# A change to a kernel

A Trainium2 kernel in raw Bass. Each change is traced through the code before it is run; then its result is given, and at the end why.

## The inputs

The reference program's inputs, by name, type and shape:

~~~text
x: float32 [2, 1024, 256]
ctx_1024: float32 [2, 154, 256]
mask_BxSxS2_fk1: float32 [2, 1024, 154]
mask_BxS_ff1: float32 [2, 1024]
mask_BxS2_ik0: int32 [2, 154]
g_xattn: float32 [2]
g_ffn: float32 [2]
L0_xattn_Wq: float32 [256, 256]
L0_xattn_bq: float32 [256]
L0_xattn_Wk: float32 [256, 256]
L0_xattn_bk: float32 [256]
L0_xattn_Wv: float32 [256, 256]
L0_xattn_bv: float32 [256]
L0_xattn_Wo: float32 [256, 256]
L0_xattn_bo: float32 [256]
L0_ffn_W_up: float32 [1024, 256]
L0_ffn_W_down: float32 [256, 1024]
L0_ffn_W_q: float32 [512, 256]
L0_ffn_keys: float32 [4, 64, 2, 64]
L0_ffn_down_embed: float32 [1024, 256]
L0_ffn_up_embed: float32 [1024, 256]
L1_xattn_Ws: float32 [256, 256]
L1_xattn_W: float32 [256, 256]
L1_xattn_w: float32 [256, 1]
L1_xattn_b: float32 [1, 256]
L1_xattn_Wcw: float32 [1, 256]
L1_xattn_bcw: float32 [1]
L1_xattn_Wcb: float32 [1, 256]
L1_xattn_bcb: float32 [1]
L1_ffn_router_w: float32 [8, 256]
L1_ffn_w1: float32 [8, 1024, 256]
L1_ffn_b1: float32 [8, 1024]
L1_ffn_w2: float32 [8, 256, 1024]
L1_ffn_b2: float32 [8, 256]
~~~

## The kernel

This version passes the check below. Parts that the changes do not touch are left out, as marked.

~~~python
from contextlib import ExitStack
import numpy as np
import concourse.bass as bass
from concourse import mybir
ALU = mybir.AluOpType
ACT = mybir.ActivationFunctionType
F32 = mybir.dt.float32
BF16 = mybir.dt.bfloat16
I32 = mybir.dt.int32
U32 = mybir.dt.uint32
AX = mybir.AxisListType
P = 128
B, S, D = 2, 1024, 256
M = 154
NT = B * S // P
NTB = S // P
DC = D // P
H, HD = 16, 16
HG = P // HD
MT = M - P
TQ = 4
FF = 1024
FC = FF // P
PH, NK, TOPK = 4, 64, 8
NE = 1024
NX = NE // NK
MASKED = -(2.0 ** 100)
FAR = 3.0e38
EPS = 1e-5
NTU = 4
UN = NTU * P
UNITS = NT // NTU
IT, TI = 4, 39
TR = 10
RI = 4 * TR
R = IT * RI
RING = 13
E = 8
MOE_TILES = 2 * B * S // P + E - 1
VW = 32
NEG = -1e30
def build(nc, t, out):
    ctx = ExitStack()
    with ctx:
        WORDS = 53200
        arena = ctx.enter_context(nc.sbuf_tensor("arena", [P, WORDS], F32))
        top = [0]
        def words(n, at=None):
            o = top[0] if at is None else at
            if at is None:
                top[0] += n
            assert o + n <= WORDS, (o, n)
            return arena[:, o:o + n]
        def sem(name):
            return ctx.enter_context(nc.semaphore(name))
# ... lines 56 to 74 left out
        before = words(P)
# ... lines 76 to 193 left out
        rho_d = nc.dram_tensor("rho_d", (UNITS, R, UN), F32, kind="Internal").ap()
        rows_d = nc.dram_tensor("rows_d", (MOE_TILES * P, D), F32, kind="Internal").ap()
        outs_d = nc.dram_tensor("outs_d", (MOE_TILES * P, D), F32, kind="Internal").ap()
        bias_d = nc.dram_tensor("bias_d", (3, E, FF + D), BF16, kind="Internal").ap()
        pa = ctx.enter_context(nc.psum_tensor("pa", [P, 4, 512], F32))
        pf = ctx.enter_context(nc.psum_tensor("pf", [P, 3, 512], F32))
        pr = ctx.enter_context(nc.psum_tensor("pr", [P, 512], F32))[:, :]
# ... lines 201 to 307 left out
        CONSTS = 19
        A_STEPS = 7
        F_STEPS = 21
        N_STEPS = 3
        G_STEPS = 2
        ORDER = [(r, c, j) for r in range(TR) for c in range(DC) for j in range(4) if 4 * r + j < TI]
        ROUND = len(ORDER)
        HALF = R // 2
        T = NT * E
        FUSED = [(4, 3, 0, 0, 0, 1, 1), (7, 1, 0, 3, 1, 1, 1), (8, 4, 1, 0, 1, 1, 1), (12, 2, 2, 0, 1, 1, 1),
# ... lines 318 to 341 left out
                for j in range(TQ):
                    dst = v_rest[MT * j:MT * j + MT, b, :, :].rearrange("p (q j) e -> p q j e", j=TQ)[:, :, j, :]
                    src = v_short[0:MT, b, :, :].rearrange("p (q j) e -> p q j e", j=TQ)[:, :, j, :]
                    sp.dma_start(dst, src).then_inc(v_rest_in, 16)
            sp.wait_ge(bias_split, 1)
            for k in range(3):
                sp.dma_start(bias_d[k].rearrange("e (q n) -> (e q) n", n=80), bias_part[k]).then_inc(bias_out, 16)
            sp.dma_start(rows_d.rearrange("(i p) d -> p i d", p=P),
                         zero_rows.unsqueeze(1).broadcast_to([P, MOE_TILES, D])).then_inc(zeroed, 16)
            def rho_round(u, it):
                sp.wait_ge(rho_ready, it + u * IT + 2)
                for j in range(4):
                    sp.dma_start(rho_d[u, bass.ds(it * RI + j * TR, TR), :], rho_rows[32 * j:32 * j + TR, :]).then_inc(rho_out, 16)
            def rho_load(u):
                sp.wait_ge(rho_out, 64 * IT * (u + 1) + 64)
                sp.dma_start(rho_back[u][0:HALF, :, :], rho_d[u].rearrange("(k p) n -> p k n", k=2)).then_inc(rho_in[u], 16)
            for u in range(UNITS):
                if u == UNITS - 1:
                    sp.wait_ge(feat_done, NT)
                    for e in range(E):
                        sp.dma_start(w1[:, e * DC * FF:(e + 1) * DC * FF], t["w1"][:, e * DC * FF:(e + 1) * DC * FF]).then_inc(experts_in, 16)
                        sp.dma_start(w2[:, e * FC * D:(e + 1) * FC * D], t["w2"][:, e * FC * D:(e + 1) * FC * D]).then_inc(experts_in, 16)
                with sp.Fori(0, IT) as it:
                    rho_round(u, it)
                rho_load(u)
            owner_i = owner[0:1, :].bitcast(I32)
            sp.wait_ge(bias_out, 48)
            sp.wait_ge(slots_ready, 1)
            sp.wait_ge(scattered, 16 * 2 * NT)
            def expert_of(m):
                at = owner_i[:, m:m + 1] if isinstance(m, int) else owner_i[:, bass.ds(m, 1)]
                return sp.value_load(at, min_val=0, max_val=E - 1)
            def load_rows(m):
                src = rows_d[m * P:m * P + P, :] if isinstance(m, int) else rows_d[bass.ds(m * P, P), :]
                sp.dma_start(row_in, src).then_inc(row_landed, 16)
            def load_bias_up(e):
                sp.dma_start(bias_up[0:3, :], bias_d[:, bass.ds(e, 1), 0:FF].rearrange("k e n -> k (e n)")).then_inc(bias_up_in, 16)
            def load_bias_y(e):
                sp.dma_start(bias_y[0:3, :], bias_d[:, bass.ds(e, 1), FF:FF + D].rearrange("k e n -> k (e n)")).then_inc(bias_y_in, 16)
            load_rows(0)
            load_bias_up(expert_of(0))
            load_bias_y(expert_of(0))
            sp.wait_ge(row_turned, 1)
            load_rows(1)
            sp.wait_ge(hid_made, 1)
            load_bias_up(expert_of(1))
            def expert_tile(m, ahead):
                if ahead >= 2:
                    sp.wait_ge(row_turned, m + 2)
                    load_rows(m + 2)
                    e2 = expert_of(m + 2)
                    sp.wait_ge(hid_made, m + 2)
                    load_bias_up(e2)
                sp.wait_ge(y_ready, m + 1)
                dst = outs_d[m * P:m * P + P, :] if isinstance(m, int) else outs_d[bass.ds(m * P, P), :]
                sp.dma_start(dst, row_out).then_inc(y_stored, 16)
                if ahead >= 1:
                    load_bias_y(expert_of(m + 1))
            with sp.Fori(0, MOE_TILES - 2) as m:
                expert_tile(m, 2)
            expert_tile(MOE_TILES - 2, 1)
            expert_tile(MOE_TILES - 1, 0)
            for n in range(0, NT, 4):
                sp.wait_ge(folded, 2 * (n + 4))
                sp.dma_start(out.rearrange("(i p) d -> p i d", p=P)[:, n:n + 4, :], x[:, n:n + 4, :]).then_inc(stored, 16)
            sp.wait_ge(stored, 16 * NT // 4)
        @block.gpsimd
        def _(pool):
            pool.memset(v_main[:, :, :, :], 0.0)
            pool.memset(v_short[:, :, :, :], 0.0)
            pool.memset(v_rest[:, :, :, :], 0.0)
            pool.memset(neg_half, -0.5)
            pool.memset(ones3, 1.0)
            pool.iota(steps128, [[P, NT]], base=0, channel_multiplier=0, allow_small_or_imprecise_dtypes=True)
            pool.iota(tile_no, [[1, MOE_TILES]], base=0, channel_multiplier=0, allow_small_or_imprecise_dtypes=True)
            pool.memset(zero_rows, 0.0)
            pool.iota(iota16, [[1, NX]], base=0, channel_multiplier=0,
                      allow_small_or_imprecise_dtypes=True).then_inc(ones_set, 1)
            def rstd_a(i):
                pool.wait_ge(a_var_ready, i + 1)
                nc.gpsimd.tensor_tensor(a_rstd, a_var, neg_half[:, 0:1], ALU.pow).then_inc(a_rstd_ready, 1)
            def rstd_f(i):
                pool.wait_ge(f_var_ready, i + 1)
                nc.gpsimd.tensor_tensor(f_rstd, f_var, neg_half[:, 0:1], ALU.pow).then_inc(f_rstd_ready, 1)
            def rstd_n(i):
                pool.wait_ge(n_var_ready, i + 1)
                nc.gpsimd.tensor_tensor(n_rstd, n_var, neg_half[:, 0:1], ALU.pow).then_inc(n_rstd_ready, 1)
            def front(i, one=True, two=True):
                if one:
                    rstd_f(i + 1)
                if two:
                    rstd_a(i + 2)
                rstd_n(i)
            rstd_a(0)
            rstd_f(0)
            rstd_a(1)
            with pool.Fori(0, NT - 2) as i:
                front(i)
            front(NT - 2, two=False)
            front(NT - 1, one=False, two=False)
            for u in range(UNITS):
                pool.wait_ge(var4_ready, u + 1)
                nc.gpsimd.tensor_tensor(rstd4, var4, neg_half, ALU.pow).then_inc(rstd4_ready, 1)
            pool.wait_ge(slots_ready, 1)
            pool.wait_ge(zeroed, 16)
            for n in range(NT):
                for k in range(2):
                    at = k * NT + n
                    pool.indirect_dma_start(out=rows_d, out_offset=bass.IndirectOffsetOnAxis(ap=slots[:, at:at + 1].bitcast(U32), axis=0),
                                            in_=rows4[n // NTU][:, n % NTU, :], in_offset=None).then_inc(scattered, 16)
            pool.wait_ge(scattered, 16 * 2 * NT)
            pool.wait_ge(y_stored, 16 * MOE_TILES + 16)
            for n in range(NT):
                for k in range(2):
                    at = k * NT + n
                    pool.indirect_dma_start(out=back[:, n, k, :], out_offset=None, in_=outs_d,
                                            in_offset=bass.IndirectOffsetOnAxis(ap=slots[:, at:at + 1].bitcast(U32), axis=0)).then_inc(gathered[n // 4], 16)
        @block.scalar
        def _(act):
            act.wait_ge(consts_in, 16 * CONSTS)
            nc.scalar.activation(gate[:, 4:8], gate[:, 0:4], ACT.Tanh).then_inc(gates_on, 1)
            def att_exp(i, g):
                act.wait_ge(shifted, i * 2 + g + 1)
                p = prob[:, g, :]
                nc.scalar.activation(p, p, ACT.Exp, scale=0.25).then_inc(exp_done, 1)
            def ffn_up(i):
                act.wait_ge(up_made, i + 1)
                nc.scalar.activation(up_act, pf_flat[:, 0:FF], ACT.Tanh, scale=0.5).then_inc(up_tanh, 1)
            def ffn_exp(i):
                act.wait_ge(e_in_ready, i + 1)
                nc.scalar.activation(e_in[:, :, :], e_in[:, :, :], ACT.Exp).then_inc(e_done, 1)
            def ffn_last(i):
                act.wait_ge(u_ready, i * 3 + 1)
                nc.scalar.activation(grid_rep, grid_b, ACT.Tanh, scale=0.5).then_inc(u_tanh, 1)
            def ffn_u(i, g):
                act.wait_ge(u_ready, i * 3 + g + 2)
                if g == 0:
                    act.wait_ge(down_made, i + 1)
                h = slice(g * 2 * NE, (g + 1) * 2 * NE)
                nc.scalar.activation(big2[:, h], big1[:, h], ACT.Tanh, scale=0.5).then_inc(u_tanh, 1)
            def tanh_rows(u, it, k0, k1):
                for k in range(k0, k1):
                    r, c, j = ORDER[k]
                    act.wait_ge(h_used, (it + u * IT) * ROUND + k + 1)
                    tt = it * TI + (u * NTU // NTB * M + 4 * r + j)
                    col = txt_bias[:, c, tt:tt + 1] if isinstance(tt, int) else txt_bias[:, c, bass.ds(tt, 1)]
                    nc.scalar.activation(ring[:, k % RING, :], feat_t[:, u, c, :], ACT.Tanh, bias=col).then_inc(h_ready, 1)
            def front(i, tanh=None, one=True):
                rows = (lambda k0, k1: tanh_rows(*tanh, k0, k1)) if tanh else (lambda k0, k1: None)
                ffn_exp(i)
                rows(0, 12)
                if one:
                    att_exp(i + 1, 0)
                rows(12, 16)
                ffn_up(i)
                rows(16, 32)
                if one:
                    att_exp(i + 1, 1)
                rows(32, 40)
                ffn_last(i)
                ffn_u(i, 0)
                ffn_u(i, 1)
                rows(40, ROUND)
            att_exp(0, 0)
            att_exp(0, 1)
            with act.Fori(0, NTU) as i:
                front(i)
            act.wait_ge(bias_out, 48)
            act.wait_ge(v_rest_in, 16 * TQ * B)
            for i0, n, u, it0, b, one, two in FUSED:
                act.wait_ge(feat_done, (u + 1) * NTU)
                with act.Fori(0, n) as k:
                    front(k + i0, tanh=(u, k + it0), one=one)
            act.wait_ge(feat_done, NT)
            def attend_exp(u):
                act.wait_ge(att1_in, u + 1)
                nc.scalar.activation(rho_t[:, :, :], rho_t[:, :, :], ACT.Exp).then_inc(att1_exp, 1)
            def attend_gates(u):
                act.wait_ge(gates_in, u + 1)
                nc.scalar.activation(gates3, gates3, ACT.Tanh).then_inc(gates_tanh, 1)
            for it in range(UNITS - 1):
                tanh_rows(UNITS - 1, it, 0, 16)
                attend_exp(it)
                tanh_rows(UNITS - 1, it, 16, 28)
                attend_gates(it)
                tanh_rows(UNITS - 1, it, 28, ROUND)
            tanh_rows(UNITS - 1, IT - 1, 0, ROUND)
            attend_exp(UNITS - 1)
            attend_gates(UNITS - 1)
            act.wait_ge(picks_in, 1)
            nc.scalar.activation(route[:, 0:T], route[:, 0:T], ACT.Exp).then_inc(picks_exp, 1)
            nc.scalar.preload_act_table(ACT.Gelu_apprx_tanh)
            with act.Fori(0, MOE_TILES) as m:
                act.wait_ge(hid_made, m + 1)
                nc.scalar.activation(hid, pa_flat[:, 0:FF], ACT.Gelu_apprx_tanh).then_inc(hid_ready, 1)
        @block.vector
        def _(dve):
            steps = [0]
            def link(ins):
                steps[0] += 1
                ins.then_inc(setup_step, 1)
                dve.wait_ge(setup_step, steps[0])
            dve.sem_inc(rho_ready, 1)
            dve.sem_inc(rho_out, 64)
            dve.sem_inc(y_stored, 16)
            dve.wait_ge(consts_in, 16 * CONSTS)
            nc.vector.tensor_copy(ident_bf, ident)
            dve.wait_ge(setup_mm, 1)
            for c in range(DC):
                nc.vector.memset(txt_bias[:, c, B * M:B * M + 2], 0.0)
                v = nc.vector.tensor_scalar(txt_bias[:, c, 0:B * M], pa[:, c, 0:B * M], b_txt[:, c:c + 1], None, ALU.add)
            link(v)
            dve.wait_ge(setup_mm, 2)
            for c in range(DC):
                v = nc.vector.tensor_scalar(k_t[:, c, :], pf[:, c, 0:B * M], bk[:, c:c + 1], None, ALU.add)
            link(v)
            for g in range(DC):
                for j in range(2):
                    v = nc.vector.tensor_scalar(k_blocks[:, :, g, j * M:(j + 1) * M], k_t[:, g, :].rearrange("p (b m) -> p b m", b=B),
                                                even_odd[:, j:j + 1], None, ALU.mult)
            dve.wait_ge(setup_mm, 3)
            dve.wait_ge(ones_set, 1)
            bv_h = bv.rearrange("p (h e) -> p h e", h=H)
            for b in range(B):
                nc.vector.memset(v_main[:, b, :, HD:HD + 1], 1.0)
                nc.vector.memset(v_short[0:MT, b, :, HD:HD + 1], 1.0)
                nc.vector.tensor_tensor(v_main[:, b, :, 0:HD], pa[:, 2 + b, 0:D].rearrange("p (h e) -> p h e", h=H),
                                        bv_h, ALU.add)
                v = nc.vector.tensor_tensor(v_short[0:MT, b, :, 0:HD],
                                            pa[0:MT, 2 + b, D:2 * D].rearrange("p (h e) -> p h e", h=H),
                                            bv_h[0:MT], ALU.add)
                v.then_inc(ones_set, 1)
            dve.wait_ge(gates_on, 1)
            nc.vector.tensor_scalar(gate[:, 6:7], gate[:, 6:7], 0.5, None, ALU.mult).then_inc(setup_done, 1)
            dve.wait_ge(setup_done, 1)
            link(nc.vector.tensor_copy(bias_part[0], bias_all))
            link(nc.vector.tensor_tensor(bias_left, bias_all, bias_part[0], ALU.subtract))
            link(nc.vector.tensor_copy(bias_part[1], bias_left))
            link(nc.vector.tensor_tensor(bias_left, bias_left, bias_part[1], ALU.subtract))
            nc.vector.tensor_copy(bias_part[2], bias_left).then_inc(bias_split, 1)
            nc.vector.memset(window[:, :, :], 0.0)
            nc.vector.memset(q_bias[:, :, :], -FAR)
            nc.vector.memset(gate_rows[:, :, :, :], 0.0)
            link(nc.vector.memset(ones, 1.0))
            for c in range(DC):
                nc.vector.tensor_copy(window[:, c, 31:32], w_rho[:, c:c + 1])
            dve.wait_ge(setup_mm, 4)
            for its, n in ((slice(0, IT - 1), TI), (slice(IT - 1, IT), M - (IT - 1) * TI)):
                n_it = its.stop - its.start
                for j in range(4):
                    nr = (n - j + 3) // 4
                    for b in range(B):
                        for src, dst in ((q_mask, q_bias), (gate_acc[0], gate_rows[:, 0]), (gate_acc[1], gate_rows[:, 1])):
                            t0 = b * M + its.start * TI
                            sv = src[:, t0:t0 + n_it * n].rearrange("p (i t) -> p i t", i=n_it)[:, :, j:4 * (nr - 1) + j + 1:4]
                            dv = dst[:, b, :].rearrange("p (i j r) -> p i j r", i=IT, j=4)[:, its, j, 0:nr]
                            if src is q_mask:
                                v = nc.vector.tensor_scalar(dv, sv, -NEG, NEG, ALU.mult, ALU.add)
                            else:
                                v = nc.vector.tensor_copy(dv, sv)
            link(v)
            dve.wait_ge(rows_in, 64)
            link(nc.vector.tensor_scalar(mask_bias, mask, 0.0, MASKED, ALU.is_equal, ALU.mult))
            nc.vector.memset(carrier, 0.0).then_inc(setup_read, 1)
            def att_link(i, n, ins, plain=False):
                ins.then_inc(a_step, 1)
                dve.wait_ge(a_step, i * A_STEPS + n)
                if plain:
                    nc.vector.memset(carrier, 0.0)
            def ffn_link(i, n, ins, plain=False):
                ins.then_inc(f_step, 1)
                dve.wait_ge(f_step, i * F_STEPS + n)
                if plain:
                    nc.vector.memset(carrier, 0.0)
            def first_link(i, n, ins, plain=False):
                ins.then_inc(g_step, 1)
                dve.wait_ge(g_step, i * G_STEPS + n)
                if plain:
                    nc.vector.memset(carrier, 0.0)
            def norm_link(i, n, ins, plain=False):
                ins.then_inc(n_step, 1)
                dve.wait_ge(n_step, i * N_STEPS + n)
                if plain:
                    nc.vector.memset(carrier, 0.0)
            def row_of(i):
                return x[:, i, :] if isinstance(i, int) else x[:, bass.ds(i, 1), :].rearrange("p i d -> p (i d)")
            def att_norm(i):
                xi = row_of(i)
                att_link(i, 1, nc.vector.bn_stats(a_bn, xi), plain=True)
                att_link(i, 2, nc.vector.bn_aggr(a_stat, a_bn))
                nc.vector.tensor_scalar(a_var, a_stat[:, 1:2], EPS, None, ALU.add).then_inc(a_var_ready, 1)
            def att_xn(i):
                dve.wait_ge(a_rstd_ready, i + 1)
                nc.vector.tensor_scalar(a_xn, row_of(i), a_stat[:, 0:1], a_rstd, ALU.subtract, ALU.mult).then_inc(a_xn_ready, 1)
            def att_xn_t(i):
                dve.wait_ge(a_turned, i + 1)
                nc.vector.tensor_copy(a_xn_t[:, :, :].rearrange("p c n -> p (c n)"), pa[:, 0, 0:D]).then_inc(a_xn_t_ready, 1)
            def att_q(i):
                dve.wait_ge(q_made, i + 1)
                for c in range(DC):
                    v = nc.vector.tensor_scalar(q_t[:, c, :], pa[:, 1, c * P:(c + 1) * P], bq[:, c:c + 1], None, ALU.add)
                v.then_inc(q_ready, 1)
            def att_shift(i, g):
                dve.wait_ge(scores_made, i * 2 + g + 1)
                sc = pa[:, :, 0:2 * M].rearrange("p k (j m) -> p k j m", j=2)
                att_link(i, g + 3, nc.vector.tensor_reduce(row_max.rearrange("p (k j) -> p k j", k=4), sc, AX.X, ALU.max))
                mx = row_max.rearrange("p (k j) -> p k j", k=4).unsqueeze(3)
                for at, m0, m1 in ((0, 0, P), (HG * P, P, M)):
                    v = nc.vector.tensor_tensor(prob[:, g, at:at + HG * (m1 - m0)].rearrange("p (k j m) -> p k j m", k=4, j=2),
                                                sc[:, :, :, m0:m1], mx.broadcast_to([P, 4, 2, m1 - m0]), ALU.subtract)
                v.then_inc(shifted, 1)
            def att_prob_t(i, k):
                dve.wait_ge(prob_turned, i * 5 + k + 1)
                rows = TQ * MT if k == 0 else P
                if k >= 3:
                    dve.wait_ge(pv_done, i * 4 + k - 2)
                slot = 0 if k == 0 else 1 + k % 2
                nc.vector.tensor_copy(prob_t[0:rows, slot, :], pa[0:rows, k % 2, :]).then_inc(prob_t_ready, 1)
            def att_o(i):
                dve.wait_ge(pv_done, i * 4 + 4)
                nc.vector.tensor_copy(o_t[:, :, :].rearrange("p q n -> p (q n)"), pa[:, 2, :]).then_inc(o_ready, 1)
            def att_scale(i):
                dve.wait_ge(o_turned, i + 1)
                o = pa[:, 0, :].rearrange("p (h e) -> p h e", h=H)
                att_link(i, 5, nc.vector.reciprocal(r_den.unsqueeze(2), o[:, :, HD:HD + 1]))
                nc.vector.tensor_tensor(att.rearrange("p (h e) -> p h e", h=H), o[:, :, 0:HD],
                                        r_den.unsqueeze(2).broadcast_to([P, H, HD]), ALU.mult).then_inc(att_ready, 1)
            def att_att_t(i):
                dve.wait_ge(att_turned, i + 1)
                nc.vector.tensor_copy(att_t[:, :, :].rearrange("p c n -> p (c n)"), pa[:, 1, 0:D]).then_inc(att_t_ready, 1)
            def att_add(i):
                xi = row_of(i)
                dve.wait_ge(wo_made, i + 1)
                att_link(i, 6, nc.vector.tensor_tensor(proj, pa[:, 2, 0:D], bo, ALU.add))
                att_link(i, 7, nc.vector.scalar_tensor_tensor(xi, proj, gate[:, 4:5], xi, ALU.mult, ALU.add), plain=True)
# ... lines 677 to 683 left out
            def ffn_norm(i):
                first_link(i, 1, nc.vector.bn_stats(f_bn, row_of(i)), plain=True)
                first_link(i, 2, nc.vector.bn_aggr(f_stat, f_bn))
                nc.vector.tensor_scalar(f_var, f_stat[:, 1:2], EPS, None, ALU.add).then_inc(f_var_ready, 1)
            def ffn_xn(i):
                dve.wait_ge(f_rstd_ready, i + 1)
                nc.vector.tensor_scalar(f_xn, row_of(i), f_stat[:, 0:1], f_rstd, ALU.subtract, ALU.mult).then_inc(f_xn_ready, 1)
            def ffn_xn_t(i):
                dve.wait_ge(f_turned, i + 1)
                nc.vector.tensor_copy(f_xn_t[:, :, :].rearrange("p c n -> p (c n)"), pf[:, 1, 0:D]).then_inc(f_xn_t_ready, 1)
            def last_norm(i):
                norm_link(i, 2, nc.vector.bn_stats(n_bn, row_of(i)), plain=True)
                norm_link(i, 3, nc.vector.bn_aggr(n_stat, n_bn))
                nc.vector.tensor_scalar(n_var, n_stat[:, 1:2], EPS, None, ALU.add).then_inc(n_var_ready, 1)
            def last_xn(i):
                dve.wait_ge(n_rstd_ready, i + 1)
                at = slice(i, i + 1) if isinstance(i, int) else bass.ds(i, 1)
                nc.vector.tensor_copy(mean3[:, at], n_stat[:, 0:1])
                nc.vector.tensor_copy(rstd3[:, at], n_rstd)
                nc.vector.tensor_scalar(n_xn, row_of(i), n_stat[:, 0:1], n_rstd, ALU.subtract, ALU.mult).then_inc(n_xn_ready, 1)
            def last_xn_t(i):
                dve.wait_ge(n_turned, i + 1)
                nc.vector.tensor_copy(n_xn_t[:, :, :].rearrange("p c n -> p (c n)"), pf[:, 2, 0:D]).then_inc(n_xn_t_ready, 1)
            def ffn_pq(i):
                dve.wait_ge(pq_made, i + 1)
                nc.vector.tensor_copy(pq_t, pf[:, 1, :]).then_inc(pq_ready, 1)
            def ffn_up(i):
                dve.wait_ge(up_tanh, i + 1)
                nc.vector.scalar_tensor_tensor(up_t, up_act, 1.0, pf_flat[:, 0:FF], ALU.add, ALU.mult).then_inc(up_ready, 1)
# ... lines 713 to 751 left out
            def ffn_picked(i):
                ffn_link(i, 12, nc.vector.tensor_tensor(b4, sc[:, PH:2 * PH, :].unsqueeze(2).broadcast_to([P, PH, NX, NK]),
                                                        t16_.unsqueeze(3).broadcast_to([P, PH, NX, NK]), ALU.is_ge))
            def ffn_columns(i):
                dve.wait_ge(e_done, i + 1)
                nc.vector.tensor_tensor(b4, b4, e_in[:, :, 16:80].unsqueeze(2).broadcast_to([P, PH, NX, NK]), ALU.mult)
            def ffn_gated(i):
                ffn_link(i, 13, nc.vector.tensor_reduce(den4, e_in[:, :, 80:88], AX.X, ALU.add))
                ffn_link(i, 14, nc.vector.reciprocal(den4, den4))
                d4 = den4.unsqueeze(2)
                nc.vector.tensor_tensor(e_in[:, :, 0:16], e_in[:, :, 0:16], d4.broadcast_to([P, PH, 16]), ALU.mult)
                ffn_link(i, 15, nc.vector.tensor_tensor(e_in[:, :, 88:96], e_in[:, :, 88:96], d4.broadcast_to([P, PH, 8]), ALU.mult))
                nc.vector.tensor_tensor(b4, b4, e_in[:, :, 0:16].unsqueeze(3).broadcast_to([P, PH, NX, NK]), ALU.mult)
                ffn_link(i, 16, nc.vector.tensor_tensor(e_in[:, :, 88:96], e_in[:, :, 88:96], far_off.rearrange("p (h i) -> p h i", h=PH), ALU.mult))
                ffn_link(i, 17, nc.vector.tensor_tensor(gb4, grid_sel.rearrange("p (h i j) -> p h i j", h=PH, i=8),
                                                        e_in[:, :, 88:96].unsqueeze(3).broadcast_to([P, PH, 8, 8]), ALU.mult))
                ffn_link(i, 18, nc.vector.tensor_tensor(gb4, gb4, e_in[:, :, 96:104].unsqueeze(2).broadcast_to([P, PH, 8, 8]), ALU.mult))
            def ffn_weigh(i):
                dve.wait_ge(g_made, i + 1)
                nc.vector.tensor_scalar(grid_b, grid_b, pf_flat[:, NE - 1:NE], None, ALU.mult).then_inc(u_ready, 1)
                for g in range(2):
                    bh = big1[:, g * 2 * NE:(g + 1) * 2 * NE].rearrange("p (h e) -> p h e", h=2)
                    nc.vector.tensor_tensor(bh, bh, pf_flat[:, 0:NE].unsqueeze(1).broadcast_to([P, 2, NE]),
                                            ALU.mult).then_inc(u_ready, 1)
            def ffn_silu(i, k):
                if k == 2:
                    dve.wait_ge(u_tanh, i * 3 + 1)
                    nc.vector.scalar_tensor_tensor(grid, grid_rep, 1.0, grid_b, ALU.add, ALU.mult, accum_out=last_sum)
                else:
                    dve.wait_ge(u_tanh, i * 3 + k + 2)
                    h = slice(k * 2 * NE, (k + 1) * 2 * NE)
                    v = nc.vector.scalar_tensor_tensor(big1[:, h], big2[:, h], 1.0, big1[:, h], ALU.add, ALU.mult)
                    if k == 1:
                        ffn_link(i, 19, v)
            def ffn_sum(i, k):
                if k == 0:
                    ffn_link(i, 20, nc.vector.tensor_tensor(big1[:, 0:2 * NE], big1[:, 0:2 * NE], big1[:, 2 * NE:4 * NE], ALU.add))
                else:
                    ffn_link(i, 21, nc.vector.tensor_tensor(big1[:, 0:NE], big1[:, 0:NE], big1[:, NE:2 * NE], ALU.add))
                    nc.vector.tensor_scalar(big1[:, NE - 1:NE], big1[:, NE - 1:NE], last_sum, None, ALU.add).then_inc(w_ready, 1)
            def ffn_w_t(i, k):
                dve.wait_ge(w_turned, i * 2 + k + 1)
                nc.vector.tensor_copy(big2[:, 512 * k:512 * k + 512], pf[:, 0, :]).then_inc(w_t_ready, 1)
            def ffn_add(i):
                xi = row_of(i)
                dve.wait_ge(ffn_made, i + 1)
                norm_link(i, 1, nc.vector.scalar_tensor_tensor(xi, pf[:, 2, 0:D], gate[:, 6:7], xi, ALU.mult, ALU.add), plain=True)
            def ffn_feat(i, u):
                dve.wait_ge(feat_made, i + 1)
                m = i - u * NTU
                f = feat_t[:, u, :, m * P:m * P + P] if isinstance(m, int) else feat_t[:, u, :, bass.ds(m * P, P)]
                nc.vector.tensor_copy(f, pf[:, 2, 0:D].rearrange("p (c n) -> p c n", c=DC)).then_inc(feat_done, 1)
            def rho_round(u, it):
                n = it + u * IT
                dve.wait_ge(h_used, (n + 1) * ROUND + RING)
                dve.wait_ge(rho_out, n * 64 + 64)
                nc.vector.tensor_copy(rho_rows, pr).then_inc(rho_ready, 1)
            def attention(i):
                att_norm(i)
                att_xn(i)
                att_xn_t(i)
                att_q(i)
                att_shift(i, 0)
                att_shift(i, 1)
                for k in range(5):
                    att_prob_t(i, k)
                att_o(i)
                att_scale(i)
                att_att_t(i)
                att_add(i)
            def front(i, u, one=True, two=True):
                j, l = i + 1, i + 2
                ffn_limits(i)
                if one:
                    att_shift(j, 0)
                ffn_picked(i)
                ffn_columns(i)
                ffn_up(i)
                if one:
                    att_shift(j, 1)
                ffn_gated(i)
                ffn_weigh(i)
                if one:
                    for k in range(5):
                        att_prob_t(j, k)
                    att_o(j)
                ffn_silu(i, 2)
                ffn_silu(i, 0)
                if one:
                    att_scale(j)
                ffn_silu(i, 1)
                if one:
                    att_att_t(j)
                ffn_sum(i, 0)
                if one:
                    att_add(j)
                    ffn_norm(j)
                if two:
                    att_norm(l)
                ffn_sum(i, 1)
                if one:
                    ffn_xn(j)
                if two:
                    att_xn(l)
                if one:
                    ffn_xn_t(j)
                if two:
                    att_xn_t(l)
                ffn_w_t(i, 0)
                if one:
                    ffn_pq(j)
                ffn_w_t(i, 1)
                if one:
                    ffn_best(j)
                ffn_add(i)
                last_norm(i)
                if two:
                    att_q(l)
                last_xn(i)
                last_xn_t(i)
                ffn_feat(i, u)
# ... lines 873 to 890 left out
            def late_link(ins):
                late[0] += 1
                ins.then_inc(late_step, 1)
                dve.wait_ge(late_step, late[0])
# ... lines 895 to 1008 left out
            def take_rows(m):
                dve.wait_ge(row_turned, m + 1)
                nc.vector.tensor_copy(row_t, pf[:, 0, 0:D]).then_inc(row_t_ready, 1)
            def take_hid(m):
                for k in range(2):
                    dve.wait_ge(hid_turned, m * 2 + k + 1)
                    nc.vector.tensor_copy(hid_t[:, 512 * k:512 * k + 512], pf[:, 1 + k, :]).then_inc(hid_t_ready, 1)
            def take_y(m):
                dve.wait_ge(y_made, m + 1)
                dve.wait_ge(y_stored, m * 16 + 16)
                nc.vector.tensor_copy(row_out, pa[:, 2, 0:D]).then_inc(y_ready, 1)
# ... lines 1020 to 1037 left out
        def _(pe):
# ... lines 1039 to 1064 left out
            def att_turn(i):
                pe.wait_ge(a_xn_ready, i + 1)
                for c in range(DC):
                    v = turn(pa[:, 0, c * P:(c + 1) * P], a_xn[:, c * P:(c + 1) * P], ident)
                v.then_inc(a_turned, 1)
            def att_q(i):
                pe.wait_ge(a_xn_t_ready, i + 1)
                for g in range(DC):
                    for k in range(DC):
                        v = mm(pa[:, 1, g * P:(g + 1) * P], wq[:, k, g * P:(g + 1) * P], a_xn_t[:, k, :], start=k == 0, stop=k == 1)
                v.then_inc(q_made, 1)
            def att_scores(i, b, g):
                if g == 0:
                    pe.wait_ge(q_ready, i + 1)
                else:
                    pe.wait_ge(shifted, i * 2 + g)
                for k in range(4):
                    rows = slice(32 * k, 32 * k + 32)
                    mm(pa[:, k, 0:2 * M], q_t[rows, g, :], k_blocks[rows, b, g, :], start=True, stop=False)
                for k in range(4):
                    mb = mask_bias[:, i * M:(i + 1) * M] if isinstance(i, int) else mask_bias[:, bass.ds(i * M, M)]
                    v = mm(pa[:, k, 0:2 * M], ident_bf, mb.unsqueeze(1).broadcast_to([P, 2, M]), start=False, stop=True)
                v.then_inc(scores_made, 1)
            def att_prob(i, k):
                if k == 0:
                    pe.wait_ge(exp_done, i * 2 + 2)
                if k >= 2:
                    pe.wait_ge(prob_t_ready, i * 5 + k - 1)
                for j in range(TQ):
                    if k == 0:
                        v = turn(pa[0:TQ * MT, k % 2, j * P:(j + 1) * P],
                                 prob[:, j // 2, HG * P + (j % 2) * TQ * MT:HG * P + (j % 2 + 1) * TQ * MT], ident)
                    else:
                        h = TQ * ((k - 1) % 2) + j
                        v = turn(pa[:, k % 2, j * P:(j + 1) * P], prob[:, (k - 1) // 2, h * P:(h + 1) * P], ident)
                v.then_inc(prob_turned, 1)
            def att_pv(i, b, q):
                pe.wait_ge(prob_t_ready, i * 5 + q + 2)
                for j in range(TQ):
                    mm(pa[VW * j:VW * j + VW, 2, q * P:(q + 1) * P], v_rest[0:TQ * MT, b, TQ * q + j, :],
                       prob_t[0:TQ * MT, 0, q * P:(q + 1) * P], start=True, stop=False)
                for j in range(TQ):
                    v = mm(pa[VW * j:VW * j + VW, 2, q * P:(q + 1) * P], v_main[:, b, TQ * q + j, :],
                           prob_t[:, 1 + (q + 1) % 2, j * P:(j + 1) * P], start=False, stop=True)
                v.then_inc(pv_done, 1)
            def att_o(i):
                pe.wait_ge(o_ready, i + 1)
                for q in range(H // TQ):
                    v = turn(pa[:, 0, q * P:(q + 1) * P], o_t[:, q, :], ident)
                v.then_inc(o_turned, 1)
            def att_out(i):
                pe.wait_ge(att_ready, i + 1)
                for c in range(DC):
                    v = turn(pa[:, 1, c * P:(c + 1) * P], att[:, c * P:(c + 1) * P], ident)
                v.then_inc(att_turned, 1)
            def att_wo(i):
                pe.wait_ge(att_t_ready, i + 1)
                for k in range(DC):
                    v = mm(pa[:, 2, 0:D], att_t[:, k, :], wo[:, k, :], start=k == 0, stop=k == 1)
                v.then_inc(wo_made, 1)
            def ffn_turn(i):
                pe.wait_ge(f_xn_ready, i + 1)
                for c in range(DC):
                    v = turn(pf[:, 1, c * P:(c + 1) * P], f_xn[:, c * P:(c + 1) * P], ident)
                v.then_inc(f_turned, 1)
            def last_turn(i):
                pe.wait_ge(n_xn_ready, i + 1)
                for c in range(DC):
                    v = turn(pf[:, 2, c * P:(c + 1) * P], n_xn[:, c * P:(c + 1) * P], ident)
                v.then_inc(n_turned, 1)
            def ffn_pq(i):
                pe.wait_ge(f_xn_t_ready, i + 1)
                for e in range(4):
                    for k in range(DC):
                        v = mm(pf[:, 1, e * P:(e + 1) * P], w_pq[:, k, e * P:(e + 1) * P], f_xn_t[:, k, :], start=k == 0, stop=k == 1)
                v.then_inc(pq_made, 1)
            def ffn_up(i):
                pe.wait_ge(sims_read, i + 1)
                for f in range(FC):
                    for k in range(DC):
                        v = mm(pf_flat[:, f * P:(f + 1) * P], w_up[:, k, f * P:(f + 1) * P], f_xn_t[:, k, :], start=k == 0, stop=k == 1)
                v.then_inc(up_made, 1)
            def ffn_sims(i):
                pe.wait_ge(pq_ready, i + 1)
                for e in range(4):
                    v = mm(pf[:, 1, e * P:(e + 1) * P], pq_t[:, e * P:(e + 1) * P], keys[:, e, :], start=True, stop=True)
                v.then_inc(sims_made, 1)
            def ffn_g(i):
                pe.wait_ge(up_ready, i + 1)
                for n in range(2):
                    for k in range(DC):
                        v = mm(pf[:, n, :], f_xn_t[:, k, :], de[:, k, n * 512:(n + 1) * 512], start=k == 0, stop=k == 1)
                v.then_inc(g_made, 1)
            def ffn_down(i):
                for f in range(FC):
                    v = mm(pf[:, 2, 0:D], up_t[:, f * P:(f + 1) * P], w_down[:, f, :], start=f == 0, stop=False)
                v.then_inc(down_made, 1)
            def ffn_w(i, k):
                if k == 0:
                    pe.wait_ge(w_ready, i + 1)
                else:
                    pe.wait_ge(w_t_ready, i * 2 + 1)
                for e in range(4 * k, 4 * k + 4):
                    v = turn(pf[:, 0, (e % 4) * P:(e % 4 + 1) * P], big1[:, e * P:(e + 1) * P], ident)
                v.then_inc(w_turned, 1)
            def ffn_out(i, k):
                pe.wait_ge(w_t_ready, i * 2 + k + 1)
                for e in range(4 * k, 4 * k + 4):
                    v = mm(pf[:, 2, 0:D], big2[:, e * P:(e + 1) * P], ue[:, e, :], start=False, stop=e == NE // P - 1)
                if k == 1:
                    v.then_inc(ffn_made, 1)
            def ffn_feat(i):
                pe.wait_ge(n_xn_t_ready, i + 1)
                for c in range(DC):
                    for k in range(DC):
                        v = mm(pf[:, 2, c * P:(c + 1) * P], w_feat[:, k, c * P:(c + 1) * P], n_xn_t[:, k, :], start=k == 0, stop=k == 1)
                v.then_inc(feat_made, 1)
            def tanh_rows(u, it, k0, k1):
                n0 = (it + u * IT) * ROUND
                for k in range(k0, k1, 4):
                    m = min(4, ROUND - k)
                    if k == 0:
                        pe.wait_ge(rho_ready, it + u * IT + 1)
                    pe.wait_ge(h_ready, n0 + k + m)
                    for kk in range(k, k + m):
                        r, c, j = ORDER[kk]
                        last = c == DC - 1 and 4 * (r + 1) + j >= TI
                        v = mm(pr[32 * j:32 * j + 32, :], window[:, c, 31 - r:63 - r], ring[:, kk % RING, :],
                               start=r == 0 and c == 0, stop=last)
                    v.then_inc(h_used, m)
            def attention(i, b):
                att_turn(i)
                att_q(i)
                att_scores(i, b, 0)
                att_scores(i, b, 1)
                att_prob(i, 0)
                att_prob(i, 1)
                for q in range(H // TQ):
                    if q < 3:
                        att_prob(i, q + 2)
                    att_pv(i, b, q)
                att_o(i)
                att_out(i)
                att_wo(i)
            def front(i, b, tanh=None, one=True, two=True):
                rows = (lambda k0, k1: tanh_rows(*tanh, k0, k1)) if tanh else (lambda k0, k1: None)
                j, l = i + 1, i + 2
                if one:
                    att_scores(j, b, 0)
                rows(0, 4)
                ffn_up(i)
                rows(4, 16)
                if one:
                    att_scores(j, b, 1)
                rows(16, 24)
                ffn_g(i)
                rows(24, 36)
                ffn_down(i)
                rows(36, 44)
                if one:
                    att_prob(j, 0)
                    att_prob(j, 1)
                    att_prob(j, 2)
                    att_pv(j, b, 0)
                    att_prob(j, 3)
                    att_pv(j, b, 1)
                rows(44, 48)
                if one:
                    att_prob(j, 4)
                    att_pv(j, b, 2)
                    att_pv(j, b, 3)
                    att_o(j)
                rows(48, 52)
                if one:
                    att_out(j)
                rows(52, 56)
                if one:
                    att_wo(j)
                rows(56, 60)
                if one:
                    ffn_turn(j)
                if two:
                    att_turn(l)
                rows(60, 64)
                ffn_w(i, 0)
                if one:
                    ffn_pq(j)
                ffn_w(i, 1)
                ffn_out(i, 0)
                rows(64, 68)
                if one:
                    ffn_sims(j)
                ffn_out(i, 1)
                if two:
                    att_q(l)
                rows(68, 72)
                last_turn(i)
                rows(72, 76)
                ffn_feat(i)
                rows(76, ROUND)
            attention(0, 0)
            ffn_turn(0)
            att_turn(1)
            ffn_pq(0)
            ffn_sims(0)
            att_q(1)
            with pe.Fori(0, NTU) as i:
                front(i, 0)
            for i0, n, u, it0, b, one, two in FUSED:
                with pe.Fori(0, n) as k:
                    front(k + i0, b, (u, k + it0), one, two)
            def rho_turn(u):
                pe.wait_ge(rho_in[u], 16)
                if u == 0:
                    pe.wait_ge(feat_done, NT)
                for n in range(NTU):
                    for k in range(2):
                        at = (n % 2) * R + k * HALF
                        v = turn(pa[:, n // 2, at:at + HALF], rho_back[u][0:HALF, k, n * P:(n + 1) * P], ident[0:HALF, 0:HALF])
                v.then_inc(rho_turned, 1)
            def rows4_turn(u, k):
                pe.wait_ge(rows4_ready, u * NTU + 2 * k + 2)
                for m in range(2 * k, 2 * k + 2):
                    for c in range(DC):
                        v = turn(pf[:, k, ((m % 2) * DC + c) * P:((m % 2) * DC + c + 1) * P], rows4[u][:, m, c * P:(c + 1) * P], ident)
                v.then_inc(rows4_turned, 1)
            def router(u):
                pe.wait_ge(rows4_t_ready, u * 2 + 2)
                for m in range(NTU):
                    for c in range(DC):
                        v = mm(pa[:, 2, m * E:(m + 1) * E], rows_t[:, m, c * P:(c + 1) * P], w_router[:, c, :], start=c == 0, stop=c == 1)
                v.then_inc(router_made, 1)
            for it in range(UNITS - 1):
                rho_turn(it)
                tanh_rows(UNITS - 1, it, 0, 40)
                rows4_turn(it, 0)
                rows4_turn(it, 1)
                tanh_rows(UNITS - 1, it, 40, 56)
                router(it)
                tanh_rows(UNITS - 1, it, 56, ROUND)
            tanh_rows(UNITS - 1, IT - 1, 0, ROUND)
            rho_turn(UNITS - 1)
            rows4_turn(UNITS - 1, 0)
            rows4_turn(UNITS - 1, 1)
            router(UNITS - 1)
            pe.wait_ge(pick_ready, 1)
            mm(pf[:, 0, 0:T], before, route[:, 6 * T:7 * T], start=True, stop=True)
            mm(pf[:, 0, T:2 * T], ones, route[:, 6 * T:7 * T], start=True, stop=True).then_inc(ranks_made, 1)
            owner_i = owner[0:1, :].bitcast(I32)
            def expert_of(m):
                at = owner_i[:, m:m + 1] if isinstance(m, int) else owner_i[:, bass.ds(m, 1)]
                return pe.value_load(at, min_val=0, max_val=E - 1)
            def turn_rows(m):
                pe.wait_ge(row_landed, m * 16 + 16)
                for c in range(DC):
                    v = turn(pf[:, 0, c * P:(c + 1) * P], row_in[:, c * P:(c + 1) * P], ident)
                v.then_inc(row_turned, 1)
            def up(m):
                e = expert_of(m)
                pe.wait_ge(row_t_ready, m + 1)
                pe.wait_ge(bias_up_in, m * 16 + 16)
                for n in range(2):
                    for k in range(DC):
                        mm(pa[:, n, :], row_t[:, k * P:(k + 1) * P], w1[:, bass.ds((e * DC + k) * FF + n * 512, 512)], start=k == 0, stop=False)
                    v = mm(pa[:, n, :], ones3[0:3, :], bias_up[0:3, n * 512:(n + 1) * 512], start=False, stop=True)
                v.then_inc(hid_made, 1)
            def turn_hid(m):
                pe.wait_ge(hid_ready, m + 1)
                for f in range(FC):
                    v = turn(pf[:, 1 + f // 4, (f % 4) * P:(f % 4 + 1) * P], hid[:, f * P:(f + 1) * P], ident)
                    if f % 4 == 3:
                        v.then_inc(hid_turned, 1)
            def down(m):
                e = expert_of(m)
                for f in range(FC):
                    if f % 4 == 0:
                        pe.wait_ge(hid_t_ready, m * 2 + f // 4 + 1)
                    mm(pa[:, 2, 0:D], hid_t[:, f * P:(f + 1) * P], w2[:, bass.ds((e * FC + f) * D, D)], start=f == 0, stop=False)
                pe.wait_ge(bias_y_in, m * 16 + 16)
                mm(pa[:, 2, 0:D], ones3[0:3, :], bias_y[0:3, :], start=False, stop=True).then_inc(y_made, 1)
            pe.wait_ge(slots_ready, 1)
            pe.wait_ge(experts_in, 32 * E)
            turn_rows(0)
            up(0)
            turn_rows(1)
            with pe.Fori(0, MOE_TILES - 2) as m:
                turn_hid(m)
                up(m + 1)
                turn_rows(m + 2)
                down(m)
            turn_hid(MOE_TILES - 2)
            up(MOE_TILES - 1)
            down(MOE_TILES - 2)
            turn_hid(MOE_TILES - 1)
            down(MOE_TILES - 1)
def kernel(**inputs):
    import concourse.bacc as bacc
    from concourse.bass_utils import run_bass_kernel_spmd
    a = {k: np.asarray(v) for k, v in inputs.items()}
    def chunks(w):
        return np.ascontiguousarray(w.reshape(-1, P, w.shape[-1]).transpose(1, 0, 2))
    keys = a["L0_ffn_keys"]
    key_blocks = np.zeros((P, 4, P), keys.dtype)
    for e in range(4):
        for j in range(2):
            key_blocks[64 * j:64 * j + 64, e, 64 * j:64 * j + 64] = keys[2 * (e % 2) + j, :, e // 2, :].T
    lay = {
        "x": a["x"].reshape(B * S, D),
        "mask": a["mask_BxSxS2_fk1"].reshape(B * S, M),
        "ctx_t": chunks(a["ctx_1024"].reshape(B * M, D).T),
        "gates": np.concatenate([a["g_xattn"], a["g_ffn"]]).reshape(4),
        "wq_t": chunks(a["L0_xattn_Wq"].T), "wk_t": chunks(a["L0_xattn_Wk"].T),
        "wv_t": chunks(a["L0_xattn_Wv"].T), "wo_t": chunks(a["L0_xattn_Wo"].T),
        "bq": a["L0_xattn_bq"].reshape(DC, P).T, "bk": a["L0_xattn_bk"].reshape(DC, P).T,
        "bv": a["L0_xattn_bv"], "bo": a["L0_xattn_bo"],
        "w_up_t": chunks(a["L0_ffn_W_up"].T), "w_down_t": chunks(a["L0_ffn_W_down"].T),
        "w_pq_t": chunks(a["L0_ffn_W_q"].T), "keys": key_blocks,
        "de_t": chunks(a["L0_ffn_down_embed"].T), "ue": chunks(a["L0_ffn_up_embed"]),
        "w_feat": chunks(a["L1_xattn_W"]), "w_txt": chunks(a["L1_xattn_Ws"]),
        "b_txt": a["L1_xattn_b"].reshape(DC, P).T,
        "w_rho": a["L1_xattn_w"].reshape(DC, P).T,
        "gate_w": np.stack([a["L1_xattn_Wcw"][0], a["L1_xattn_Wcb"][0]]).reshape(2, DC, P).transpose(2, 0, 1),
        "gate_bias": np.concatenate([a["L1_xattn_bcw"], a["L1_xattn_bcb"]]),
        "q_mask": a["mask_BxS2_ik0"].reshape(B * M),
        "w_router": chunks(a["L1_ffn_router_w"].T),
        "expert_bias": np.concatenate([a["L1_ffn_b1"], a["L1_ffn_b2"]], axis=1).reshape(P, 80),
        "w1": a["L1_ffn_w1"].reshape(E, FF, DC, P).transpose(3, 0, 2, 1).reshape(P, E * DC * FF),
        "w2": a["L1_ffn_w2"].reshape(E, D, FC, P).transpose(3, 0, 2, 1).reshape(P, E * FC * D),
        "before": (np.arange(P)[:, None] < np.arange(P)[None, :]).astype(np.float32),
        "ident": np.eye(P, dtype=np.float32),
        "even_odd": (np.arange(P)[:, None] // HD % 2 == np.arange(2)[None, :]).astype(np.float32),
    }
    nc = bacc.Bacc("TRN2", target_bir_lowering=False, num_devices=1)
    arrays, t = {}, {}
    for name, v in lay.items():
        v = np.ascontiguousarray(v)
        arrays["in_" + name] = v
        t[name] = nc.dram_tensor("in_" + name, v.shape, mybir.dt.from_np(v.dtype), kind="ExternalInput").ap()
    out = nc.dram_tensor("out_0", (B * S, D), F32, kind="ExternalOutput").ap()
    build(nc, t, out)
    r = run_bass_kernel_spmd(nc, [arrays], core_ids=[0])
    return np.asarray(r.results[0]["out_0"]).reshape(B, S, D)
~~~

## The check

Each version is built for the chip and then run in the instruction-level simulator with its race detector on. The run must end, and the outputs must be finite and agree with the reference within bounds. A version can fail by a data race, a semaphore race, a deadlock, NaN or inf, wrong values, a read of memory that it has not written, or a refusal by the build. The simulator fills memory that was never written with NaN and refuses most reads of bytes that still belong to an earlier tile. The race detector takes semaphore waits and drains, with what follows from them, as order. Queue order serves between TensorE's matmuls and transposes, except in the row-tile case below; on another engine it does not order a compute instruction's write after an earlier compute instruction's read, whatever the distance. It also counts as data races, when nothing orders them, two engines on one PSUM bank and 32-partition quadrant, reads included; two matmuls from different row tiles of one tiling mode into one bank and quadrant; and two Pool instructions in which different Q7 cores both read or both write the same 16 partitions, the cores being counted from each operand's start partition. A wait on an engine's compute instruction covers its earlier compute instructions. Most reads of SBUF or PSUM bytes last written under another tensor's name are refused, padding included.

## Change 1, to the kernel above

~~~diff
--- before.py
+++ after.py
@@ -489,15 +489,15 @@
             def front(i, tanh=None, one=True):
                 rows = (lambda k0, k1: tanh_rows(*tanh, k0, k1)) if tanh else (lambda k0, k1: None)
                 ffn_exp(i)
-                rows(0, 12)
+                rows(0, 8)
                 if one:
                     att_exp(i + 1, 0)
-                rows(12, 16)
+                rows(8, 12)
                 ffn_up(i)
-                rows(16, 32)
+                rows(12, 28)
                 if one:
                     att_exp(i + 1, 1)
-                rows(32, 40)
+                rows(28, 40)
                 ffn_last(i)
                 ffn_u(i, 0)
                 ffn_u(i, 1)
@@ -1213,14 +1213,14 @@
                     att_scores(j, b, 0)
                 rows(0, 4)
                 ffn_up(i)
-                rows(4, 16)
+                rows(4, 12)
                 if one:
                     att_scores(j, b, 1)
-                rows(16, 24)
+                rows(12, 20)
                 ffn_g(i)
-                rows(24, 36)
+                rows(20, 32)
                 ffn_down(i)
-                rows(36, 44)
+                rows(32, 40)
                 if one:
                     att_prob(j, 0)
                     att_prob(j, 1)
@@ -1228,19 +1228,19 @@
                     att_pv(j, b, 0)
                     att_prob(j, 3)
                     att_pv(j, b, 1)
-                rows(44, 48)
+                rows(40, 44)
                 if one:
                     att_prob(j, 4)
                     att_pv(j, b, 2)
                     att_pv(j, b, 3)
                     att_o(j)
+                rows(44, 48)
+                if one:
+                    att_out(j)
                 rows(48, 52)
                 if one:
-                    att_out(j)
-                rows(52, 56)
-                if one:
                     att_wo(j)
-                rows(56, 60)
+                rows(52, 60)
                 if one:
                     ffn_turn(j)
                 if two:
@@ -1261,7 +1261,7 @@
                 last_turn(i)
                 rows(72, 76)
                 ffn_feat(i)
-                rows(76, ROUND)
+                rows(76, 76)
             attention(0, 0)
             ffn_turn(0)
             att_turn(1)
~~~

### Trace

1. Hunks in order.
 - ACT `front`: row pieces change from 0-12 / 12-16 / 16-32 / 32-40 to 0-8 / 8-12 / 12-28 / 28-40; `rows(40, ROUND)` stays. Touches `ring`, `h_used`, `h_ready` and their order against `exp_done`, `up_tanh`.
 - PE `front`, first part: 4-16, 16-24, 24-36, 36-44 become 4-12, 12-20, 20-32, 32-40. Touches `pr`, `window`, `ring`, `h_ready`, `h_used`.
 - PE `front`, middle: 44-48 becomes 40-44, 44-48 goes before `att_out(j)`, 48-52 before `att_wo(j)`, then 52-60 in one piece.
 - PE `front`, end: `rows(76, ROUND)` becomes `rows(76, 76)`. Touches the last matmuls into `pr` and the last `h_used` increments of a round.

2. ROUND by hand. `ORDER` takes r in 0..9, c in 0..1, j in 0..3 with `4 * r + j < TI` = 39. For r = 0..8 every j qualifies (4*8+3 = 35), so 9*8 = 72 entries. For r = 9, j = 0, 1, 2 qualify, so 6 more. ROUND = 78, and 78 = 6*13, so ring slots line up from one round to the next. Entries 72..74 are r=9, c=0; 75, 76, 77 are r=9, c=1, j=0, 1, 2.

3. ACT coverage: 0-8, 8-12, 12-28, 28-40, 40-78 is contiguous, 78 tanh rows per trip. ACT's count into `h_ready` is still 78.

4. PE coverage: 0-4, 4-12, 12-20, 20-32, 32-40, 40-44, 44-48, 48-52, 52-60, 60-64, 64-68, 68-72, 72-76, then 76-76. The loop `for k in range(k0, k1, 4)` with k0 = k1 = 76 has no trip. Each piece is a multiple of 4 wide, so `m = min(4, ROUND - k)` is 4 everywhere and no piece overshoots its end. PE therefore does 76 rows in a fused trip, and `v.then_inc(h_used, m)` adds 76. Entries 76 and 77 are neither multiplied nor counted.

5. Starting value of `h_used`. The line that sets it is left out. ACT waits `(it + u * IT) * ROUND + k + 1`, which is 1 at the first row, and DVE waits `(n + 1) * ROUND + RING`. In the passing code PE cannot pass its 78 rows of round 0 until `rho_ready` reaches 2, so a credit below 13 could never meet DVE's 91. A credit above 13 would let ACT overwrite a ring slot of 13 that PE has not used. The passing version thus fixes the credit at 13.

6. Do the new interleavings in round 0 hang on their own, before the end of the round? ACT rows 0-7 need `h_used` 8, met by 13. `att_exp(j,0)` needs `shifted` from the scores PE issues ahead of `rows(0, 4)`. ACT rows 8-11 need 12, met. ACT `ffn_up` needs `up_made`, which PE reaches after 4 rows, already made. ACT rows 12-27 need up to 28, so 15 PE rows: PE reaches 16 in its 12-20 piece with `h_ready` 16, which ACT supplies since rows up to 15 need 16 and PE has 12 + 13 = 25. No cycle there.

7. Further on: ACT `att_exp(j,1)` needs scores g=1, issued by PE after 12 rows. PE `rows(12, 20)` needs 20 tanh rows; ACT issues 28 before that exp. PE `ffn_g` needs `up_ready`, behind `up_tanh`, done. ACT rows 28-39 need 27 PE rows; PE 20-32 gives 28 with `h_ready` 28, already there. PE `rows(32, 40)` needs 40, which ACT reaches ahead of `ffn_last`. PE `rows(40, 44)` needs ACT past `ffn_u`, which asks for `u_ready` (from `ffn_weigh`, after `g_made`) and `down_made`; PE has issued both `ffn_g` and `ffn_down` by then. The moved pieces run through round 0.

8. Data order of the moved matmuls: they write only `pr`, a separate PSUM tensor from `pa` and `pf`, and each four wait `pe.wait_ge(h_ready, n0 + k + m)`. ACT reuses slot k % 13 after `h_used` covers the row 13 earlier. Round 1, k = 0 needs 79 = 66 rows + 13, and row 65 is in slot 0. This closes any ring race.

9. End of round 0 (FUSED's first entry `(4, 3, 0, 0, 0, 1, 1)`: u = 0, it = 0, n = 0). `h_used` = 13 + 76 = 89. DVE's `rho_round` runs `dve.wait_ge(h_used, (n + 1) * ROUND + RING)` = 78 + 13 = 91. Can anything add the missing 2? The printed increments of `h_used` besides the credit are PE's `v.then_inc(h_used, m)` alone, so they must come from PE's next trip.

10. PE's second trip, it = 1: `att_scores` comes first, then `rows(0, 4)` with k == 0 and `pe.wait_ge(rho_ready, it + u * IT + 1)` = 2. `rho_ready` holds 1 from `dve.sem_inc(rho_ready, 1)`. Its other printed increment is on `nc.vector.tensor_copy(rho_rows, pr).then_inc(rho_ready, 1)`, which stands behind the wait for 91. PE waits for DVE, DVE waits for PE.

11. Where `rho_round` is called on DVE is left out. Its position cannot rescue the run: for PE to start round 1 the copy of round 0 must be done, and that copy needs 91. SP likewise stops at `sp.wait_ge(rho_ready, it + u * IT + 2)` = 2.

12. ACT in trip 2 can run rows k = 0..10 at most (78 + 11 = 89), then blocks at k = 11 needing 90. Row 10 reuses slot 10, last read by row 75, which was done. So no stale overwrite is met before everything stops.

13. Values: the groups of j = 1 and j = 2 in `pr` lose their `stop=last` matmul, and the sums would lack rows 76 and 77. DVE never reaches that read in round 0, so wrong values are not met first. The tail's `tanh_rows(UNITS - 1, it, 56, ROUND)` stays whole, but lies behind the fused loops.

14. Weighing: the reshuffled pieces close; dropping entries 76 and 77 leaves `h_used` at 89 against 91 while PE needs `rho_ready` 2. This is certain on every schedule, and meets no race beforehand on the printed lines. The forecast is a hang in the second trip of the first fused loop.

Verdict before the run: it deadlocks (chance of passing: 2 in 100).

### Result

The version deadlocked.

~~~text
DeadlockException: Deadlock detected!
simulate(): machine quiescent with 7 timeline(s) still parked — deadlock:
  Core 0: PE waits for DVE, DVE waits for PE.
  The program has branches, so an instruction said to be still to come may never run.
  Core 0: PE is stuck at I-10483 (FusedRegOps, just before kernel.py:1192): rho_ready (Sem167) is 1 and must be >= 2. DVE I-5286 (TensorCopy, kernel.py:808) would add 1, but comes 1 instruction after I-10439, where DVE is stuck; 9 more instructions would add to it.
  Core 0: DVE is stuck at I-10439 (FusedRegOps, just before kernel.py:808): h_used (Sem166) is 89 and must be >= 91. PE I-7322 (Matmult, kernel.py:1192) adds 4 on each pass of its loop, and PE is stuck in that loop at I-10483; 193 more instructions would add to it.
  Core 0: PL is stuck at I-474 (TensorTensor, kernel.py:425): f_var_ready (Sem133) is 6 and must be >= 7. DVE I-5142 (TensorScalarPtr, kernel.py:687) adds 1 on each pass of its loop, and DVE is stuck in that loop at I-10439; 4 more instructions would add to it.
  Core 0: SP is stuck at I-10121 (FusedRegOps, just before kernel.py:354): rho_ready (Sem167) is 1 and must be >= 2. DVE I-5286 (TensorCopy, kernel.py:808) would add 1, but comes 1 instruction after I-10439, where DVE is stuck; 9 more instructions would add to it.
  Core 0: ACT is stuck at I-842 (Activation, kernel.py:466): shifted (Sem121) is 12 and must be >= 13. DVE I-5008 (TensorTensor, kernel.py:650) adds 1 on each pass of its loop, and DVE is stuck in that loop at I-10439; 9 more instructions would add to it.
~~~

## Trying a fix

Steps 9 and 10 found it: `rows(76, 76)` leaves DVE at `h_used` 89 of 91, so PE stays at `rho_ready` 1 of 2; SP lacks that same copy. ACT at `shifted` 12 of 13 and Pool at `f_var_ready` 6 of 7 wait behind DVE. Restoring `ROUND` supplies both missing rows.

~~~diff
--- before.py
+++ after.py
@@ -1262,5 +1262,5 @@
                 rows(72, 76)
                 ffn_feat(i)
-                rows(76, 76)
+                rows(76, ROUND)
             attention(0, 0)
             ffn_turn(0)
~~~

PE again issues all 78 rows; its last piece has `m` = 2, so `h_used` reaches 91 and DVE can copy `pr` and raise `rho_ready`. The final matmuls of j = 1 and 2 are restored too. The moved pieces stay: PE's `rows(32, 40)` needs only what ACT makes before `ffn_last`, and ACT's rows up to 40 need 27 PE rows, of which 32 precede `ffn_down`. A left-out line remains the small risk. Chance of passing: 95 in 100.

The patched version passed the check.

The run confirms the patch, though not on a chip: with 78 rows the wait is met, a cure that adds no needless order. It takes back the last hunk; the moved pieces stay, none tested alone. No other printed piece is cut short. The forecast's "need 27 PE rows, of which 32 precede `ffn_down`" is false as put: 27 are needed, and PE issues 32 ahead of `ffn_down`.

## Why change 1 failed

The rule is the code's own arithmetic: a wait whose count only rows that themselves stand behind it could complete is never met. Before the change the last piece ran to `ROUND`, so each round gave its full count before PE asked for the next copy. A chip would hang too (not run); the Trainium skill's page on debugging hangs lists unsatisfiable semaphore waits as a usual cause.

The trace in hindsight. The forecast of a hang was right, by the real cause. Steps 4, 9 and 10 decided it, and the message confirms them.

Step 12 is false: "then blocks at k = 11 needing 90". ACT stops earlier, after its first eight rows of the second trip, at `att_exp(i + 1, 0)`, because DVE is already stuck.

The credit of 13 in step 5 was inferred, since its line is left out; 89 − 76 settles it. Step 11's unseen place of `rho_round` proved harmless.

To carry over. When a change re-cuts a loop's rows into pieces, add up the pieces against the round's length, last piece included, and compare the resulting semaphore total with the consumer's wait, especially where the producer's next round waits on that consumer.
